# A change to a kernel

A Trainium2 kernel in raw Bass. Each change is traced through the code before it is run; then its result is given, and at the end why.

## The inputs

From the reference program:

~~~python
kernel_name = 'mk_rec_standalone_d1_rec_r8_21c91a'
~~~

The reference program's inputs, by name, type and shape:

~~~text
r_dense: float32 [512, 13]
r_sparse_idx: int32 [512, 26]
L0_rec_emb_tables: float32 [26, 12500, 64]
L0_rec_dw1: float32 [13, 64]
L0_rec_db1: float32 [64]
L0_rec_dw2: float32 [64, 64]
L0_rec_db2: float32 [64]
L0_rec_ow1: float32 [2079, 512]
L0_rec_ob1: float32 [512]
L0_rec_ow2: float32 [512, 256]
L0_rec_ob2: float32 [256]
L0_rec_ow3: float32 [256, 128]
L0_rec_ob3: float32 [128]
L0_rec_ow4: float32 [128, 1]
L0_rec_ob4: float32 [1]
~~~

## The kernel

This version passes the check below.

~~~python
from contextlib import ExitStack
import concourse.bass as bass
from concourse import mybir
B = 512
NF = 26
V = 12500
D = 64
ND = 13
NE = NF + 1
H1, H2, H3 = 512, 256, 128
P = 128
TILES = B // P
LAST = TILES - 1
FIELD_CHUNKS = NF // 2
QUAD = 32
GROUPS = [(0, 4), (4, 8), (8, 12), (12, 13)]
NG = len(GROUPS)
SLOTS = 7
QUAD_SLOTS = [6, 6, 7, 7]
PLACES = 4 * SLOTS
DENSE_PLACE = SLOTS - 1
IDLE_PLACE = 2 * SLOTS - 1
EVEN_PLACE = 2 * SLOTS
ODD_PLACES = [0, 1, 2, 3, 7, 8, 9, 10, 4, 5, 11, 12, 27]
ONES_ROW = PLACES
CHUNKS = FIELD_CHUNKS + SLOTS
W_GROUP = 4
W_GROUPS = CHUNKS // W_GROUP
BANK_FROM = [0, P // 2, P]
EARLY = LAST * P
PACE = 256
Z1_STEPS = [(0, 1), (1, 2), (2, 4)]
K1 = H1 // P
LAYER2_STEPS = [[(0, 0)], [(0, 1), (1, 0), (1, 1)], [(0, 2), (0, 3), (1, 2), (1, 3)]]
DENSE_X, DENSE_W1, DENSE_W2, DENSE_B1, DENSE_B2 = 0, B, B + D, B + 2 * D, B + 2 * D + 1
DENSE_COLS = B + 2 * D + 2
IDENT, OW2, OW3 = 0, P, P + 4 * H2
OW4 = OW3 + 2 * H3
OB2, OB3, OB4 = OW4 + 1, OW4 + 3, OW4 + 4
SMALL_COLS = OW4 + 5
F32 = mybir.dt.float32
I32 = mybir.dt.int32
ACT = mybir.ActivationFunctionType
ALU = mybir.AluOpType
def place(field):
    return EVEN_PLACE + field // 2 if field % 2 == 0 else ODD_PLACES[field // 2]
def build(nc, idx, tables, dense_pack, small_pack, w1, out):
    with ExitStack() as ctx:
        def sb(name, shape, dt=F32):
            return ctx.enter_context(nc.sbuf_tensor(name, shape, dt))
        def ps(name, shape):
            return ctx.enter_context(nc.psum_tensor(name, shape, F32))
        def sem(name):
            return ctx.enter_context(nc.semaphore(name))
        idx_raw = sb("idx_raw", [P, TILES, NF], I32)
        idx_wrap = sb("idx_wrap", [P, TILES, NF], I32)
        idx_pos = sb("idx_pos", [P, TILES, NF], I32)
        table_base = sb("table_base", [P, TILES, NF], I32)
        rows = sb("rows", [P, TILES, NF], I32)
        gathered = sb("gathered", [P, TILES, NF, D])
        pace = sb("pace", [P, TILES * NF, PACE], mybir.dt.uint8)
        dense_sb = sb("dense_sb", [D, DENSE_COLS])
        small = sb("small", [P, SMALL_COLS])
        dense_h = sb("dense_h", [D, B])
        dense_emb = sb("dense_emb", [D, B])
        w = sb("w", [P, CHUNKS, H1])
        emb = sb("emb", [P, B, PLACES])
        pairs = sb("pairs", [P, TILES, SLOTS, P])
        z1 = sb("z1", [P, TILES, H1])
        z1t = sb("z1t", [P, K1, B])
        z2t = sb("z2t", [P, H2 // P, B])
        z3t = sb("z3t", [P, B])
        y = sb("y", [1, B])
        ident = small[:, IDENT:IDENT + P]
        ow2 = small[:, OW2:OW2 + 4 * H2].rearrange("p (k n) -> p k n", k=4)
        ow3 = small[:, OW3:OW3 + 2 * H3].rearrange("p (k n) -> p k n", k=2)
        ow4 = small[:, OW4:OW4 + 1]
        turned = [ps(f"turned{i}", [P, 512]) for i in range(2)]
        inter = [ps(f"inter{i}", [P, 512]) for i in range(2)]
        acc = [ps(f"acc{t}", [P, H1]) for t in range(TILES)]
        dense_mm1, dense_mm2 = inter[0][0:D, :], inter[1][0:D, :]
        idx_in = sem("idx_in")
        later_idx_in = sem("later_idx_in")
        base_made = sem("base_made")
        idx_step = sem("idx_step")
        rows_ready = sem("rows_ready")
        rows_done = sem("rows_done")
        dense_in = sem("dense_in")
        small_in = sem("small_in")
        w_in = [sem(f"w_in{i}") for i in range(W_GROUPS)]
        dense_mm = sem("dense_mm")
        dense_act = sem("dense_act")
        ones_set = sem("ones_set")
        group_in = [[sem(f"group_in{t}_{g}") for g in range(NG)] for t in range(TILES)]
        group_turned = sem("group_turned")
        kept_act = sem("kept_act")
        kept_dve = sem("kept_dve")
        dense_placed = sem("dense_placed")
        inter_done = sem("inter_done")
        moved_act = sem("moved_act")
        moved_dve = sem("moved_dve")
        acc_done = sem("acc_done")
        z1_done = sem("z1_done")
        z1_turn = sem("z1_turn")
        z1t_done = sem("z1t_done")
        z2_mm = sem("z2_mm")
        z2_act = sem("z2_act")
        z2_dve = sem("z2_dve")
        z3_mm = sem("z3_mm")
        z3_act = sem("z3_act")
        y_mm = sem("y_mm")
        y_done = sem("y_done")
        y_out = sem("y_out")
        block = ctx.enter_context(nc.Block())
        def tile_of(t):
            return slice(t * P, (t + 1) * P)
        def evens(t, g):
            c0, c1 = GROUPS[g]
            return emb[:, tile_of(t), EVEN_PLACE + c0:EVEN_PLACE + c1].rearrange("p b c -> p c b")
        def odds(t, g):
            c0, c1 = GROUPS[g]
            if g == 2:
                return emb[0:D, tile_of(t), 0:2 * SLOTS].rearrange("p b (h s) -> p h s b", s=SLOTS)[:, :, 4:6, :]
            first = ODD_PLACES[c0]
            return emb[0:D, tile_of(t), first:first + c1 - c0].rearrange("p b c -> p c b")
        def turned_odds(g):
            c0, c1 = GROUPS[g]
            bank = turned[g % 2][D:P, 0:(c1 - c0) * P]
            if g == 2:
                return bank.rearrange("p (h s b) -> p h s b", h=2, s=2)
            return bank.rearrange("p (c b) -> p c b", b=P)
        def turned_all(g):
            c0, c1 = GROUPS[g]
            return turned[g % 2][:, 0:(c1 - c0) * P].rearrange("p (c b) -> p c b", b=P)
        def move(copy, t, k, quads):
            b0, b1 = BANK_FROM[k:k + 2]
            bank = inter[k]
            for j in quads:
                for q in range(4):
                    top = QUAD_SLOTS[q]
                    src = bank[QUAD * j:QUAD * j + PLACES, 0:(b1 - b0) // 4 * PLACES] \
                        .rearrange("p (n g) -> p n g", g=PLACES)[:, :, SLOTS * q:SLOTS * q + top]
                    dst = pairs[QUAD * q:QUAD * q + PLACES, t, 0:top, b0:b1] \
                        .rearrange("p s (n j) -> p n s j", j=4)[:, :, :, j]
                    last = copy(dst, src)
            return last
        def z1_bank(t, step):
            return (inter[0], inter[1], turned[0])[step] if t == LAST else acc[t]
        @block.sync
        def _(sp):
            sp.dma_start(idx_raw[:, 0:1, :], idx[:, 0:1, :]).then_inc(idx_in, 16)
            sp.dma_start(idx_raw[:, 1:TILES, :], idx[:, 1:TILES, :]).then_inc(later_idx_in, 16)
            for g in range(W_GROUPS):
                groups = slice(g * W_GROUP, (g + 1) * W_GROUP)
                sp.dma_start(w[:, groups, :], w1[:, groups, :]).then_inc(w_in[g], 16)
            sp.wait_ge(y_done, 2)
            sp.dma_start(out, y[:]).then_inc(y_out, 16)
            sp.wait_ge(y_out, 16)
        @block.gpsimd
        def _(pool):
            nc.gpsimd.iota(table_base[:], pattern=[[0, TILES], [V, NF]], base=0,
                           channel_multiplier=0).then_inc(base_made, 1)
            pool.wait_ge(rows_ready, 1)
            for t in range(TILES):
                if t == 1:
                    pool.wait_ge(rows_done, 1)
                for g, (c0, c1) in enumerate(GROUPS):
                    for s in range(2 * c0, 2 * c1):
                        pool.indirect_dma_start(
                            out=gathered[:, t, s, :], out_offset=None, in_=tables,
                            in_offset=bass.IndirectOffsetOnAxis(ap=rows[:, t, s:s + 1], axis=0),
                        ).then_inc(group_in[t][g], 16)
                        nc.gpsimd.memset(pace[:, t * NF + s, :], 0)
        @block.tensor
        def _(pe):
            pe.wait_ge(dense_in, 16)
            nc.tensor.matmul(dense_mm1, dense_sb[0:ND, DENSE_W1:DENSE_W1 + D],
                             dense_sb[0:ND, DENSE_X:DENSE_X + B], start=True, stop=True).then_inc(dense_mm, 1)
            pe.wait_ge(dense_act, 1)
            nc.tensor.matmul(dense_mm2, dense_sb[:, DENSE_W2:DENSE_W2 + D],
                             dense_h[:], start=True, stop=True).then_inc(dense_mm, 1)
            pe.wait_ge(small_in, 16)
            def turn(t, g):
                c0, c1 = GROUPS[g]
                pe.wait_ge(group_in[t][g], 2 * (c1 - c0) * 16)
                if g >= 2:
                    kept(t, g - 2)
                elif t:
                    kept(t - 1, g + 2)
                for c in range(c0, c1):
                    mm = nc.tensor.transpose(turned[g % 2][:, (c - c0) * P:(c - c0 + 1) * P],
                                             gathered[:, t, 2 * c:2 * c + 2, :].rearrange("p f d -> p (f d)"), ident)
                mm.then_inc(group_turned, 1)
            def kept(t, g):
                pe.wait_ge(kept_dve if g % 2 else kept_act, t * 2 + g // 2 + 1)
            def field_products(t, g):
                if t == 0:
                    pe.wait_ge(w_in[g], 16)
                kept(t, g)
                for c in range(*GROUPS[g]):
                    nc.tensor.matmul(acc[t][:], emb[:, tile_of(t), place(2 * c)], w[:, c, :],
                                     start=(c == 0), stop=False)
            def interactions(t, banks=(0, 1)):
                if t == 0:
                    pe.wait_ge(dense_placed, 1)
                kept(t, 2)
                kept(t, 3)
                if t:
                    moved(t - 1)
                for k in banks:
                    for b in range(BANK_FROM[k], BANK_FROM[k + 1]):
                        j, n = b % 4, (b - BANK_FROM[k]) // 4
                        mm = nc.tensor.matmul(inter[k][QUAD * j:QUAD * j + PLACES, n * PLACES:(n + 1) * PLACES],
                                              emb[0:D, t * P + b, :], emb[0:D, t * P + b, :], start=True, stop=True)
                    mm.then_inc(inter_done, 1)
            def moved(t):
                pe.wait_ge(moved_act, t + 1)
                pe.wait_ge(moved_dve, t + 1)
            def pair_product(t):
                if t == 0:
                    pe.wait_ge(w_in[W_GROUPS - 2], 16)
                    pe.wait_ge(w_in[W_GROUPS - 1], 16)
                moved(t)
                for s in range(SLOTS):
                    mm = nc.tensor.matmul(acc[t][:], pairs[:, t, s, :], w[:, FIELD_CHUNKS + s, :],
                                          start=False, stop=(s == SLOTS - 1))
                mm.then_inc(acc_done, 1)
            def z1_to_features(t, steps):
                for step, (k0, k1) in enumerate(steps):
                    pe.wait_ge(z1_done, t + step + 1)
                    bank = z1_bank(t, step)
                    for k in range(k0, k1):
                        mm = nc.tensor.transpose(bank[:, k * P:(k + 1) * P],
                                                 z1[:, t, k * P:(k + 1) * P], ident)
                    mm.then_inc(z1_turn, 1)
            def layer2(samples, done, steps, banks):
                n = samples.stop - samples.start
                for step, products in enumerate(steps):
                    pe.wait_ge(z1t_done, done + step + 1)
                    for m, k in products:
                        mm = nc.tensor.matmul(banks[m][:, 0:n], ow2[:, k, m * P:(m + 1) * P],
                                              z1t[:, k, samples], start=(k == 0), stop=(k == K1 - 1))
                        if k == K1 - 1:
                            mm.then_inc(z2_mm, 1)
            def layer3(samples, part, bank):
                n = samples.stop - samples.start
                pe.wait_ge(z2_act, part + 1)
                nc.tensor.matmul(bank[:, 0:n], ow3[:, 0, :], z2t[:, 0, samples], start=True, stop=False)
                pe.wait_ge(z2_dve, part + 1)
                nc.tensor.matmul(bank[:, 0:n], ow3[:, 1, :], z2t[:, 1, samples], start=False, stop=True) \
                  .then_inc(z3_mm, 1)
            def layer4(samples, part, bank):
                n = samples.stop - samples.start
                pe.wait_ge(z3_act, part + 1)
                nc.tensor.matmul(bank[0:1, 0:n], ow4, z3t[:, samples], start=True, stop=True).then_inc(y_mm, 1)
            early, late = slice(0, EARLY), slice(EARLY, B)
            at_once = [(0, K1)]
            for t in range(TILES):
                if t:
                    interactions(t - 1)
                turn(t, 0)
                field_products(t, 0)
                if t:
                    pair_product(t - 1)
                    z1_to_features(t - 1, at_once)
                turn(t, 1)
                if t == LAST:
                    layer2(early, LAST - 1, [[(m, k) for m in range(2) for k in range(K1)]], (acc[0], acc[1]))
                field_products(t, 1)
                if t == LAST:
                    layer3(early, 0, acc[2])
                turn(t, 2)
                if t == LAST:
                    layer4(early, 0, acc[0])
                if t < LAST:
                    field_products(t, 2)
                turn(t, 3)
                if t < LAST:
                    field_products(t, 3)
            interactions(LAST, (0,))
            field_products(LAST, 2)
            interactions(LAST, (1,))
            field_products(LAST, 3)
            pair_product(LAST)
            z1_to_features(LAST, Z1_STEPS)
            layer2(late, LAST, LAYER2_STEPS, (acc[1], acc[2]))
            layer3(late, 1, turned[1])
            layer4(late, 1, inter[0])
        @block.scalar
        def _(act):
            act.dma_start(dense_sb[:], dense_pack).then_inc(dense_in, 16)
            act.dma_start(small[:], small_pack).then_inc(small_in, 16)
            act.wait_ge(dense_in, 16)
            act.wait_ge(dense_mm, 1)
            nc.scalar.activation(dense_h[:], dense_mm1, ACT.Relu,
                                 bias=dense_sb[:, DENSE_B1:DENSE_B1 + 1]).then_inc(dense_act, 1)
            act.wait_ge(dense_mm, 2)
            nc.scalar.activation(dense_emb[:], dense_mm2, ACT.Relu,
                                 bias=dense_sb[:, DENSE_B2:DENSE_B2 + 1]).then_inc(dense_act, 1)
            act.wait_ge(small_in, 16)
            def keep(t, g):
                act.wait_ge(group_turned, t * NG + g + 1)
                nc.scalar.activation(evens(t, g), turned_all(g), ACT.Copy)
                nc.scalar.activation(odds(t, g), turned_odds(g), ACT.Copy).then_inc(kept_act, 1)
            def moves(t):
                for k in range(2):
                    act.wait_ge(inter_done, t * 2 + k + 1)
                    last = move(lambda dst, src: nc.scalar.activation(dst, src, ACT.Copy), t, k, (0, 1))
                last.then_inc(moved_act, 1)
            def z1_relu(t, steps):
                act.wait_ge(acc_done, t + 1)
                for k0, k1 in steps:
                    nc.scalar.activation(z1[:, t, k0 * P:k1 * P], acc[t][:, k0 * P:k1 * P], ACT.Relu).then_inc(z1_done, 1)
            def z2_relu(samples, part, bank):
                act.wait_ge(z2_mm, part * 2 + 1)
                nc.scalar.activation(z2t[:, 0, samples], bank[:, 0:samples.stop - samples.start], ACT.Relu,
                                     bias=small[:, OB2:OB2 + 1]).then_inc(z2_act, 1)
            def z3_relu(samples, part, bank):
                act.wait_ge(z3_mm, part + 1)
                nc.scalar.activation(z3t[:, samples], bank[:, 0:samples.stop - samples.start], ACT.Relu,
                                     bias=small[:, OB3:OB3 + 1]).then_inc(z3_act, 1)
            act.wait_ge(ones_set, 2)
            act.wait_ge(dense_act, 2)
            nc.scalar.activation(emb[0:D, :, DENSE_PLACE], dense_emb[:], ACT.Copy)
            nc.scalar.activation(pairs[0:D, :, SLOTS - 1, :], dense_emb[:].rearrange("p (t b) -> p t b", b=P),
                                 ACT.Copy).then_inc(dense_placed, 1)
            early, late = slice(0, EARLY), slice(EARLY, B)
            at_once = [(0, K1)]
            for t in range(TILES):
                keep(t, 0)
                if t:
                    moves(t - 1)
                    z1_relu(t - 1, at_once)
                if t == LAST:
                    z2_relu(early, 0, acc[0])
                    z3_relu(early, 0, acc[2])
                keep(t, 2)
            moves(LAST)
            z1_relu(LAST, Z1_STEPS)
            z2_relu(late, 1, acc[1])
            z3_relu(late, 1, turned[1])
        @block.vector
        def _(dve):
            dve.wait_ge(idx_in, 16)
            def row_numbers(n, tiles, done):
                nc.vector.tensor_scalar(idx_wrap[:, tiles, :], idx_raw[:, tiles, :], 0, V, ALU.is_lt, ALU.mult) \
                  .then_inc(idx_step, 1)
                dve.wait_ge(idx_step, n + 1)
                nc.vector.scalar_tensor_tensor(idx_pos[:, tiles, :], idx_raw[:, tiles, :], -V,
                                               idx_wrap[:, tiles, :], ALU.max, ALU.add).then_inc(idx_step, 1)
                dve.wait_ge(idx_step, n + 2)
                dve.wait_ge(base_made, 1)
                nc.vector.scalar_tensor_tensor(rows[:, tiles, :], idx_pos[:, tiles, :], V - 1,
                                               table_base[:, tiles, :], ALU.min, ALU.add).then_inc(done, 1)
            row_numbers(0, slice(0, 1), rows_ready)
            dve.wait_ge(later_idx_in, 16)
            row_numbers(2, slice(1, TILES), rows_done)
            nc.vector.memset(pairs[:], 1.0).then_inc(ones_set, 1)
            nc.vector.memset(emb[:, :, IDLE_PLACE], 0.0).then_inc(ones_set, 1)
            dve.wait_ge(small_in, 16)
            def keep(t, g):
                dve.wait_ge(group_turned, t * NG + g + 1)
                nc.vector.tensor_copy(evens(t, g), turned_all(g))
                nc.vector.tensor_copy(odds(t, g), turned_odds(g)).then_inc(kept_dve, 1)
            def moves(t):
                for k in range(2):
                    dve.wait_ge(inter_done, t * 2 + k + 1)
                    last = move(nc.vector.tensor_copy, t, k, (2, 3))
                last.then_inc(moved_dve, 1)
            def z1_features(t, steps):
                for step, (k0, k1) in enumerate(steps):
                    dve.wait_ge(z1_turn, t + step + 1)
                    nc.vector.tensor_copy(z1t[:, k0:k1, tile_of(t)],
                                          z1_bank(t, step)[:, k0 * P:k1 * P].rearrange("p (k b) -> p k b", b=P)) \
                      .then_inc(z1t_done, 1)
            def z2_relu(samples, part, bank):
                dve.wait_ge(z2_mm, part * 2 + 2)
                nc.vector.tensor_scalar(z2t[:, 1, samples], bank[:, 0:samples.stop - samples.start],
                                        small[:, OB2 + 1:OB2 + 2], 0.0, ALU.add, ALU.max).then_inc(z2_dve, 1)
            def outputs(samples, part, bank):
                dve.wait_ge(y_mm, part + 1)
                nc.vector.tensor_scalar(y[:, samples], bank[0:1, 0:samples.stop - samples.start],
                                        small[0:1, OB4:OB4 + 1], None, ALU.add).then_inc(y_done, 1)
            early, late = slice(0, EARLY), slice(EARLY, B)
            at_once = [(0, K1)]
            for t in range(TILES):
                if t:
                    moves(t - 1)
                    z1_features(t - 1, at_once)
                keep(t, 1)
                if t == LAST:
                    z2_relu(early, 0, acc[1])
                    outputs(early, 0, acc[0])
                keep(t, 3)
            moves(LAST)
            z1_features(LAST, Z1_STEPS)
            z2_relu(late, 1, acc[2])
            outputs(late, 1, inter[0])
def lay_out(inputs):
    import numpy as np
    def given(name):
        return np.asarray(inputs[name])
    ow1 = given("L0_rec_ow1")
    w1 = np.zeros((P, CHUNKS, H1), ow1.dtype)
    fields = ow1[D:NE * D].reshape(FIELD_CHUNKS, P, H1)
    w1[:, 0:FIELD_CHUNKS] = fields.transpose(1, 0, 2)
    places = [DENSE_PLACE, *(place(s) for s in range(NF))]
    for g in range(1, NE):
        q, slot = divmod(places[g], SLOTS)
        for f in range(g):
            pair = NE * D + f * NE - f * (f + 1) // 2 + g - f - 1
            w1[QUAD * q + places[f], FIELD_CHUNKS + slot] = ow1[pair]
    w1[0:D, CHUNKS - 1] = ow1[0:D]
    w1[ONES_ROW, FIELD_CHUNKS] = given("L0_rec_ob1")
    dense_pack = np.zeros((D, DENSE_COLS), ow1.dtype)
    dense_pack[0:ND, DENSE_X:DENSE_X + B] = given("r_dense").T
    dense_pack[0:ND, DENSE_W1:DENSE_W1 + D] = given("L0_rec_dw1")
    dense_pack[:, DENSE_W2:DENSE_W2 + D] = given("L0_rec_dw2")
    dense_pack[:, DENSE_B1] = given("L0_rec_db1")
    dense_pack[:, DENSE_B2] = given("L0_rec_db2")
    small = np.zeros((P, SMALL_COLS), ow1.dtype)
    small[:, IDENT:IDENT + P] = np.eye(P, dtype=ow1.dtype)
    small[:, OW2:OW2 + 4 * H2] = given("L0_rec_ow2").reshape(4, P, H2).transpose(1, 0, 2).reshape(P, -1)
    small[:, OW3:OW3 + 2 * H3] = given("L0_rec_ow3").reshape(2, P, H3).transpose(1, 0, 2).reshape(P, -1)
    small[:, OW4:OW4 + 1] = given("L0_rec_ow4")
    small[:, OB2:OB2 + 2] = given("L0_rec_ob2").reshape(2, P).T
    small[:, OB3] = given("L0_rec_ob3")
    small[0, OB4] = given("L0_rec_ob4")[0]
    idx = given("r_sparse_idx").reshape(TILES, P, NF).transpose(1, 0, 2)
    return {
        "idx": np.ascontiguousarray(idx),
        "tables": given("L0_rec_emb_tables").reshape(NF * V, D),
        "dense_pack": dense_pack,
        "small_pack": small,
        "w1": w1,
    }
def kernel(**inputs):
    import concourse.bacc as bacc
    from concourse.bass_utils import run_bass_kernel_spmd
    nc = bacc.Bacc("TRN2", target_bir_lowering=False, num_devices=1)
    arrays = lay_out(inputs)
    args = [nc.dram_tensor(name, a.shape, mybir.dt.from_np(a.dtype), kind="ExternalInput").ap()
            for name, a in arrays.items()]
    out = nc.dram_tensor("out", (1, B), F32, kind="ExternalOutput").ap()
    build(nc, *args, out)
    got = run_bass_kernel_spmd(nc, [arrays], core_ids=[0])
    return got.results[0]["out"].reshape(B, 1)
~~~

## The check

Each version is built for the chip and then run in the instruction-level simulator with its race detector on. The run must end, and the outputs must be finite and agree with the reference within bounds. A version can fail by a data race, a semaphore race, a deadlock, NaN or inf, wrong values, a read of memory that it has not written, or a refusal by the build. The simulator fills memory that was never written with NaN and refuses most reads of bytes that still belong to an earlier tile. The race detector takes semaphore waits and drains, with what follows from them, as order. Queue order serves between TensorE's matmuls and transposes, except in the row-tile case below; on another engine it does not order a compute instruction's write after an earlier compute instruction's read, whatever the distance. It also counts as data races, when nothing orders them, two engines on one PSUM bank and 32-partition quadrant, reads included; two matmuls from different row tiles of one tiling mode into one bank and quadrant; and two Pool instructions in which different Q7 cores both read or both write the same 16 partitions, the cores being counted from each operand's start partition. A wait on an engine's compute instruction covers its earlier compute instructions. Most reads of SBUF or PSUM bytes last written under another tensor's name are refused, padding included.

## Change 1, to the kernel above

~~~diff
--- before.py
+++ after.py
@@ -28,7 +28,8 @@
 W_GROUPS = CHUNKS // W_GROUP
 BANK_FROM = [0, P // 2, P]
 EARLY = LAST * P
-PACE = 256
+PACE = 192
+HOLDS = [7, 10]
 Z1_STEPS = [(0, 1), (1, 2), (2, 4)]
 K1 = H1 // P
 LAYER2_STEPS = [[(0, 0)], [(0, 1), (1, 0), (1, 1)], [(0, 2), (0, 3), (1, 2), (1, 3)]]
@@ -92,6 +93,7 @@
         dense_act = sem("dense_act")
         ones_set = sem("ones_set")
         group_in = [[sem(f"group_in{t}_{g}") for g in range(NG)] for t in range(TILES)]
+        gathers_held = sem("gathers_held")
         group_turned = sem("group_turned")
         kept_act = sem("kept_act")
         kept_dve = sem("kept_dve")
@@ -170,7 +172,10 @@
                             out=gathered[:, t, s, :], out_offset=None, in_=tables,
                             in_offset=bass.IndirectOffsetOnAxis(ap=rows[:, t, s:s + 1], axis=0),
                         ).then_inc(group_in[t][g], 16)
-                        nc.gpsimd.memset(pace[:, t * NF + s, :], 0)
+                        paced = nc.gpsimd.memset(pace[:, t * NF + s, :], 0)
+                        if t and s in HOLDS:
+                            paced.then_inc(gathers_held, 1)
+                            pool.wait_ge(inter_done, 2 * (t - 1) + HOLDS.index(s) + 1)
         @block.tensor
         def _(pe):
             pe.wait_ge(dense_in, 16)
@@ -190,29 +195,37 @@
                 for c in range(c0, c1):
                     mm = nc.tensor.transpose(turned[g % 2][:, (c - c0) * P:(c - c0 + 1) * P],
                                              gathered[:, t, 2 * c:2 * c + 2, :].rearrange("p f d -> p (f d)"), ident)
+                if t == LAST and g == NG - 1:
+                    moved(t - 1)
+                    mm = nc.tensor.transpose(inter[0][:, 0:P],
+                                             gathered[:, t, 2 * c0:2 * c0 + 2, :].rearrange("p f d -> p (f d)"), ident)
                 mm.then_inc(group_turned, 1)
             def kept(t, g):
                 pe.wait_ge(kept_dve if g % 2 else kept_act, t * 2 + g // 2 + 1)
-            def field_products(t, g):
+                if t == LAST and g == NG - 1:
+                    pe.wait_ge(kept_act, t * 2 + 3)
+            def field_products(t, g, chunks=None):
                 if t == 0:
                     pe.wait_ge(w_in[g], 16)
                 kept(t, g)
-                for c in range(*GROUPS[g]):
+                for c in range(*(chunks or GROUPS[g])):
                     nc.tensor.matmul(acc[t][:], emb[:, tile_of(t), place(2 * c)], w[:, c, :],
                                      start=(c == 0), stop=False)
-            def interactions(t, banks=(0, 1)):
-                if t == 0:
-                    pe.wait_ge(dense_placed, 1)
-                kept(t, 2)
-                kept(t, 3)
-                if t:
-                    moved(t - 1)
-                for k in banks:
-                    for b in range(BANK_FROM[k], BANK_FROM[k + 1]):
-                        j, n = b % 4, (b - BANK_FROM[k]) // 4
-                        mm = nc.tensor.matmul(inter[k][QUAD * j:QUAD * j + PLACES, n * PLACES:(n + 1) * PLACES],
-                                              emb[0:D, t * P + b, :], emb[0:D, t * P + b, :], start=True, stop=True)
-                    mm.then_inc(inter_done, 1)
+            def interactions(t, k):
+                if k == 0:
+                    if t == 0:
+                        pe.wait_ge(dense_placed, 1)
+                    kept(t, 2)
+                    kept(t, 3)
+                    if t:
+                        moved(t - 1)
+                if t < LAST:
+                    pe.wait_ge(gathers_held, 2 * t + k + 1)
+                for b in range(BANK_FROM[k], BANK_FROM[k + 1]):
+                    j, n = b % 4, (b - BANK_FROM[k]) // 4
+                    mm = nc.tensor.matmul(inter[k][QUAD * j:QUAD * j + PLACES, n * PLACES:(n + 1) * PLACES],
+                                          emb[0:D, t * P + b, :], emb[0:D, t * P + b, :], start=True, stop=True)
+                mm.then_inc(inter_done, 1)
             def moved(t):
                 pe.wait_ge(moved_act, t + 1)
                 pe.wait_ge(moved_dve, t + 1)
@@ -257,29 +270,32 @@
             at_once = [(0, K1)]
             for t in range(TILES):
                 if t:
-                    interactions(t - 1)
+                    interactions(t - 1, 0)
                 turn(t, 0)
+                if t:
+                    interactions(t - 1, 1)
                 field_products(t, 0)
                 if t:
                     pair_product(t - 1)
                     z1_to_features(t - 1, at_once)
                 turn(t, 1)
-                if t == LAST:
-                    layer2(early, LAST - 1, [[(m, k) for m in range(2) for k in range(K1)]], (acc[0], acc[1]))
-                field_products(t, 1)
-                if t == LAST:
-                    layer3(early, 0, acc[2])
-                turn(t, 2)
-                if t == LAST:
-                    layer4(early, 0, acc[0])
                 if t < LAST:
+                    field_products(t, 1)
+                    turn(t, 2)
                     field_products(t, 2)
-                turn(t, 3)
-                if t < LAST:
+                    turn(t, 3)
                     field_products(t, 3)
-            interactions(LAST, (0,))
-            field_products(LAST, 2)
-            interactions(LAST, (1,))
+            layer2(early, LAST - 1, [[(m, k) for m in range(2) for k in range(K1)]], (acc[0], acc[1]))
+            field_products(LAST, 1)
+            layer3(early, 0, acc[2])
+            layer4(early, 0, acc[0])
+            turn(LAST, 2)
+            turn(LAST, 3)
+            c0, c1 = GROUPS[2]
+            interactions(LAST, 0)
+            field_products(LAST, 2, (c0, c0 + 2))
+            interactions(LAST, 1)
+            field_products(LAST, 2, (c0 + 2, c1))
             field_products(LAST, 3)
             pair_product(LAST)
             z1_to_features(LAST, Z1_STEPS)
@@ -302,11 +318,11 @@
                 act.wait_ge(group_turned, t * NG + g + 1)
                 nc.scalar.activation(evens(t, g), turned_all(g), ACT.Copy)
                 nc.scalar.activation(odds(t, g), turned_odds(g), ACT.Copy).then_inc(kept_act, 1)
-            def moves(t):
-                for k in range(2):
-                    act.wait_ge(inter_done, t * 2 + k + 1)
-                    last = move(lambda dst, src: nc.scalar.activation(dst, src, ACT.Copy), t, k, (0, 1))
-                last.then_inc(moved_act, 1)
+            def moves(t, k):
+                act.wait_ge(inter_done, t * 2 + k + 1)
+                last = move(lambda dst, src: nc.scalar.activation(dst, src, ACT.Copy), t, k, (0, 1))
+                if k == 1:
+                    last.then_inc(moved_act, 1)
             def z1_relu(t, steps):
                 act.wait_ge(acc_done, t + 1)
                 for k0, k1 in steps:
@@ -327,15 +343,21 @@
             early, late = slice(0, EARLY), slice(EARLY, B)
             at_once = [(0, K1)]
             for t in range(TILES):
+                if t:
+                    moves(t - 1, 0)
                 keep(t, 0)
                 if t:
-                    moves(t - 1)
+                    moves(t - 1, 1)
                     z1_relu(t - 1, at_once)
                 if t == LAST:
                     z2_relu(early, 0, acc[0])
                     z3_relu(early, 0, acc[2])
                 keep(t, 2)
-            moves(LAST)
+            act.wait_ge(group_turned, TILES * NG)
+            nc.scalar.activation(odds(LAST, NG - 1), inter[0][D:P, 0:P].rearrange("p (c b) -> p c b", b=P), ACT.Copy) \
+              .then_inc(kept_act, 1)
+            moves(LAST, 0)
+            moves(LAST, 1)
             z1_relu(LAST, Z1_STEPS)
             z2_relu(late, 1, acc[1])
             z3_relu(late, 1, turned[1])
@@ -362,11 +384,11 @@
                 dve.wait_ge(group_turned, t * NG + g + 1)
                 nc.vector.tensor_copy(evens(t, g), turned_all(g))
                 nc.vector.tensor_copy(odds(t, g), turned_odds(g)).then_inc(kept_dve, 1)
-            def moves(t):
-                for k in range(2):
-                    dve.wait_ge(inter_done, t * 2 + k + 1)
-                    last = move(nc.vector.tensor_copy, t, k, (2, 3))
-                last.then_inc(moved_dve, 1)
+            def moves(t, k):
+                dve.wait_ge(inter_done, t * 2 + k + 1)
+                last = move(nc.vector.tensor_copy, t, k, (2, 3))
+                if k == 1:
+                    last.then_inc(moved_dve, 1)
             def z1_features(t, steps):
                 for step, (k0, k1) in enumerate(steps):
                     dve.wait_ge(z1_turn, t + step + 1)
@@ -385,14 +407,19 @@
             at_once = [(0, K1)]
             for t in range(TILES):
                 if t:
-                    moves(t - 1)
+                    moves(t - 1, 0)
+                    moves(t - 1, 1)
                     z1_features(t - 1, at_once)
                 keep(t, 1)
                 if t == LAST:
                     z2_relu(early, 0, acc[1])
                     outputs(early, 0, acc[0])
-                keep(t, 3)
-            moves(LAST)
+                if t < LAST:
+                    keep(t, 3)
+            dve.wait_ge(group_turned, TILES * NG)
+            nc.vector.tensor_copy(evens(LAST, NG - 1), turned_all(NG - 1)).then_inc(kept_dve, 1)
+            moves(LAST, 0)
+            moves(LAST, 1)
             z1_features(LAST, Z1_STEPS)
             z2_relu(late, 1, acc[2])
             outputs(late, 1, inter[0])
~~~

### Trace

1. Hunks in order.
- `PACE` 256→192 shrinks `pace`; `HOLDS = [7, 10]` is new.
- New semaphore `gathers_held`.
- Pool: for t≥1 and s in 7, 10 the memset increments `gathers_held`, then Pool waits on `inter_done`.
- `turn`: at t=3, g=3 a wait `moved(2)` and a second transpose into `inter[0][:, 0:P]`, which now carries `group_turned`.
- `kept(3,3)` also waits `kept_act >= 9`.
- `field_products` takes a chunk range.
- `interactions(t,k)` does one bank and waits on `gathers_held` for t<3.
- PE order: `turn(t,0)` sits between the two banks; `layer4(early)` precedes `turn(3,2)`; group 2 products of tile 3 are split.
- ScalarE: `moves(t,k)` split around `keep(t,0)`; new copy of `inter[0][D:P, 0:P]` into `odds(3,3)`, incrementing `kept_act`.
- VectorE: `moves` split; tile 3, group 3 copies only the evens.

2. Pool counts. s=7 lies in group 0 (s 0..7), s=10 in group 1 (s 8..15). At t=1, s=7: `gathers_held`=1, wait `inter_done >= 1`; s=10: 2, wait ≥2. At t=2: 3 with ≥3, 4 with ≥4. At t=3: 5 with ≥5, 6 with ≥6. PE waits `2*t+k+1`: 1, 2 for tile 0; 3, 4 for tile 1; 5, 6 for tile 2; none for tile 3. Six increments meet six waits. `inter_done` rises once per call, to 8. Each of the two semaphores has a single incrementing engine, and each increment follows a wait on the other, so no wait has two candidate sources.

3. Can Pool and PE block each other? `interactions(0,0)` needs `gathers_held >= 1`. Pool reaches t=1, s=7 after `rows_done`, which VectorE raises before any PE-dependent wait. PE gives `inter_done`=1. `turn(1,0)` needs `group_in[1][0] >= 128`; gathers s 0..7 were issued before the hold, since the DMA precedes the memset. It needs `kept(0,2)`, `kept_act >= 2`, already met. Pool issues s 8..10 and raises 2; `interactions(0,1)` runs, `inter_done`=2, Pool issues s 11 onward, which `turn(1,1)` needs later in PE order. At t=3, `interactions(2,0)` needs 5, which needs only Pool's earlier wait `inter_done >= 4`, given in trip 2. The chain alternates without a cycle.

4. ScalarE order, trip 1: `moves(0,0)` (≥1), `keep(1,0)` (`group_turned >= 5`), `moves(0,1)` (≥2), `z1_relu(0)`. PE order: bank 0, `turn(1,0)`, bank 1, `field_products(1,0)` needing `kept_act >= 3`, then `pair_product(0)` needing `moved(0)`. ScalarE supplies these in that sequence. `moved_act` sits on the last k=1 copy and covers the k=0 copies, because a wait on a compute instruction covers earlier compute instructions of its engine. VectorE's order is unchanged in effect.

5. Does `inter[1]` lose its guard when `moved(t-1)` runs only for k=0? PE executes the k=0 call first, and that wait covers both banks' readers. For tile 0, `dense_placed` follows `act.wait_ge(dense_act, 2)`, so the reads of `dense_mm1` and `dense_mm2` are finished. While PE writes `inter[1]`, the engines read `inter[0]`: ScalarE quadrants 0, 1 and VectorE quadrants 2, 3, disjoint.

6. The new transpose into `inter[0]`. Its last readers are `moves(2,0)` on both engines; `moved(2)` waits `moved_act >= 3`, `moved_dve >= 3`. Operands: c0=12, `gathered[:, 3, 24:26, :]` as [128,128] fp32, output [128,128] fp32 in PSUM, covered by `group_in[3][3] >= 32`. `group_turned` rises once here, to 16, on the second transpose. The Trainium skill, "TensorE: Matmul & The Clock Gate", states that matmuls complete in program order, so 16 also covers the `turned[1]` transpose. Earlier interaction matmuls into the bank (K=64) were read by the moves that `moved(2)` waits for, so semaphores order them against this write.

7. The new copies. ScalarE waits 16, reads `inter[0]` partitions 64..127, columns 0..127, just written, and writes `odds(3,3)`: first = `ODD_PLACES[12]` = 27, `emb[0:64, 384:512, 27]`, shape [64,1,128] on both sides. That is field 25 transposed, the content `turned_odds(3)` had. VectorE reads `turned[1]` and writes place 14+12=26. The two engines read different banks and write different elements of `emb`. `kept_act` goes 7 (`keep(3,0)`), 8 (`keep(3,2)`), 9; the wait is 3*2+3=9. `kept_dve` goes 7 (`keep(3,1)`), 8; `kept(3,3)` waits 6+1+1=8. Counts agree. No earlier reader of `emb` tile 3 touches place 26 or 27.

8. Overwriting `inter[0]` after ScalarE's read: `interactions(3,0)` calls `kept(3,3)`, hence `kept_act >= 9`, before its matmuls. The same wait orders these K=64 matmuls after the transpose and makes place 27 visible. VectorE's `moves(3,0)` reads quadrants 2, 3 only after `inter_done >= 7`, downstream of that wait, so it cannot meet ScalarE's read.

9. Tail order for deadlock. PE: `layer2`, `field_products(3,1)`, `layer3`, `layer4`, `turn(3,2)`, `turn(3,3)`. ScalarE: `z2_relu`, `z3_relu`, `keep(3,2)` (15), new copy (16). VectorE: `z1_features(2)` (`z1t_done`=3 for `layer2`), `keep(3,1)`, `z2_relu`, `outputs`, evens copy. `layer4` needs `z3_act >= 1`, which depends on `layer3` only. `turn(3,2)` needs `kept_act >= 7` and `turn(3,3)` `kept_dve >= 7`. Each wait has its producer earlier in the chain.

10. Later PSUM reuse. `z1_to_features(3)` writes `inter[0]`, `inter[1]`, `turned[0]` after `pair_product(3)` and `moved(3)`; `turned[0]` was released at `kept_act >= 8`. `layer3(late)` writes `turned[1]` after `kept_dve >= 8`. `layer4(early)` writes `acc[0]` after `z2_act >= 1`; moving it ahead of `turn(3,2)` removes no wait.

11. Accumulation in `acc[3]`: chunks 0..3, 4..7, then (8,10), (10,12), then 12, then the pair products. Every chunk appears once and `start` is set at c=0 only. The extra transpose clears bits in `inter[0]`, where all matmuls use `start=True`. The products for chunks 8..12 read all 128 partitions of even places, covered by `kept(3,2)` and `kept(3,3)`. The `w_in` waits at t=0 remain.

12. `pace` rows are each written once, 192 bytes; space falls. A memset increment of 1 on Pool is legal.

13. Weighing. No deadlock, count mismatch or unordered access was found. The riskiest new access is the reuse of `inter[0]`: it is closed before by `moved(t - 1)` in `turn` and after by `pe.wait_ge(kept_act, t * 2 + 3)`. The handshake on `gathers_held` and `inter_done` alternates cleanly. The forecast is a pass.

Verdict before the run: it passes the check (chance of passing: 88 in 100).

### Result

The version passed the check. It also gave the right result on a Trainium2 chip.

## Why change 1 passed

A near version failed with a data race:

~~~text
PsumBankConflict: PSUM bank conflict (core 0): Activation READ(turned1) and the earlier DVE READ(turned1) both use PSUM bank 1, partitions 64-95, and nothing orders them: the earlier instruction is DVE instruction #76 and engine Activation is only synchronized with DVE instructions through #74.
Prior Instruction I-1513 : DVE TensorCopy wait:S[group_turned]>=16 out=[dt.float32@emb_set+10778:[[14336, 128], [28, 128]]] in=[dt.float32@turned1_set:[[512, 128], [1, 128]]]  update:S[kept_dve]++1
[cut]
~~~

From that version to this one:

~~~diff
--- before.py
+++ after.py
@@ -196,4 +196,8 @@
                     mm = nc.tensor.transpose(turned[g % 2][:, (c - c0) * P:(c - c0 + 1) * P],
                                              gathered[:, t, 2 * c:2 * c + 2, :].rearrange("p f d -> p (f d)"), ident)
+                if t == LAST and g == NG - 1:
+                    moved(t - 1)
+                    mm = nc.tensor.transpose(inter[0][:, 0:P],
+                                             gathered[:, t, 2 * c0:2 * c0 + 2, :].rearrange("p f d -> p (f d)"), ident)
                 mm.then_inc(group_turned, 1)
             def kept(t, g):
@@ -351,5 +355,6 @@
                 keep(t, 2)
             act.wait_ge(group_turned, TILES * NG)
-            nc.scalar.activation(odds(LAST, NG - 1), turned_odds(NG - 1), ACT.Copy).then_inc(kept_act, 1)
+            nc.scalar.activation(odds(LAST, NG - 1), inter[0][D:P, 0:P].rearrange("p (c b) -> p c b", b=P), ACT.Copy) \
+              .then_inc(kept_act, 1)
             moves(LAST, 0)
             moves(LAST, 1)
~~~

The most fragile place is the last group of the last tile, where the change splits one engine's two copies between two engines. Both wait `group_turned >= 16` and nothing orders one after the other: VectorE copies `evens(LAST, NG - 1)` and ScalarE copies `odds(LAST, NG - 1)`.

In the near version ScalarE read `turned_odds(NG - 1)`, partitions 64..127 of `turned[1]`, while VectorE read `turned_all(NG - 1)`, all 128 partitions of that bank. The message names this pair: the DVE TensorCopy I-1513 with `wait:S[group_turned]>=16`, and an Activation read of `turned1`, partitions 64-95. The deciding rule comes from the message and from the Trainium skill, "PSUM — Partial Sum Buffer": two engines on one bank and quadrant at once collide, reads against reads included, and readers can get wrong data. In the original kernel `keep(t, 3)` ran both copies on VectorE, so one engine held the bank.

This version transposes `gathered[:, t, 2 * c0:2 * c0 + 2, :]` again into `inter[0][:, 0:P]`, and ScalarE reads `inter[0][D:P, 0:P]`, another bank. The borrowed bank is guarded on both sides: `moved(t - 1)` precedes the transpose, and `pe.wait_ge(kept_act, t * 2 + 3)`, value 9, precedes the matmuls of `interactions(LAST, 0)`. VectorE next reads `inter[0]`, in `moves(LAST, 0)`, only after `inter_done >= 7`, which follows that wait.

The trace in hindsight. The forecast was right. Step 7 decided it: the two new copies read different banks, which is exactly what the near version lacked. Steps 6 and 8 closed the reuse of `inter[0]`.

One claim in step 2 is false: "each increment follows a wait on the other". The first increment of `gathers_held` (t=1, s=7) follows no wait on `inter_done`. The other five do, and all eight `inter_done` increments follow a `gathers_held` wait, the last two through the earlier wait for 6. The step's conclusion survives, since each semaphore has one incrementing engine. The counts 16, 9, 8 and the place 27 recount correctly. The result settles the handshake of step 3: the run ended.

To carry over. When copies out of one PSUM tile are split between ScalarE and VectorE behind the same wait, check that they read different banks or quadrants. Where a second bank is borrowed for this, check the wait on its earlier readers and the wait before its next matmul.
